# Perceiver block: cross-attention, linear token mixing with FIR branches, mixture-of-experts feed-forward

A Trainium2 kernel in raw Bass, and a series of changes to it. Each change is traced through the code, then its result is given.

The kernel runs one block over 512 tokens as four tiles of 128: cross-attention, a token-mixing stage with three FIR branches, then two shared and eight routed experts. Each expert weight piece lands in `early[:, which, :]` by DMA, the scalar engine's `high` rounds it into one half of a split buffer, and a `low` on the vector engine or gpsimd writes the remainder into the other half. The tensor engine multiplies the split halves, and the routed blocks run as a software pipeline in groups of `GB` = 4 inside a `Fori` on each engine. No framework orders the engines: semaphores such as `ld_raw`, `w_hi`, `w_lo`, `h1_done` and `ye_done` count pieces and products, and the reuse of a buffer waits for such a count.

## The inputs

The reference program's inputs, by name, type and shape:

~~~text
x: float32 [8, 64, 512]
ctx_1024: float32 [8, 512, 512]
L0_xattn_Wg: float32 [512, 512]
L0_xattn_bg: float32 [512]
L0_xattn_Wo: float32 [512, 512]
L0_xattn_bo: float32 [512]
L0_attn_Wq: float32 [512, 512]
L0_attn_Wk: float32 [512, 512]
L0_attn_Wv: float32 [512, 512]
L0_attn_Wb: float32 [4, 512]
L0_attn_conv_q: float32 [512, 4]
L0_attn_conv_k: float32 [512, 4]
L0_attn_conv_v: float32 [512, 4]
L0_attn_fir_s: float32 [4, 128, 3]
L0_attn_fir_m: float32 [4, 128, 15]
L0_attn_fir_l: float32 [4, 128, 63]
L0_attn_gate_w: float32 [4, 5, 512]
L0_attn_gate_b: float32 [4, 5]
L0_attn_log_temp: float32 [4, 1]
L0_attn_eps_param: float32 [4, 1]
L0_attn_norm_w: float32 [128]
L0_attn_Wo: float32 [512, 512]
L0_ffn_gate_w: float32 [8, 512]
L0_ffn_gate_bias: float32 [8]
L0_ffn_w1: float32 [8, 512, 512]
L0_ffn_w3: float32 [8, 512, 512]
L0_ffn_w2: float32 [8, 512, 512]
L0_ffn_sw1: float32 [1024, 512]
L0_ffn_sw3: float32 [1024, 512]
L0_ffn_sw2: float32 [512, 1024]
~~~

## The kernel

This version passes the check below. Parts that the changes do not touch are left out, as marked.

~~~python
from contextlib import ExitStack
import numpy as np
import concourse.bass as bass
from concourse import mybir
P = 128
B, L, D = 8, 64, 512
TK = 512
H, DV = 4, 128
NT = B * L // P
PAIR = P // L
DC = D // P
NTOK = B * L
KS, KM, KL, KC = 3, 15, 63, 4
NE, NSH, FF = 8, 2, 512
NX = NE + NSH
FC = FF // P
LAGS_PE = 16
FIR_PACE = 6
LEVELS = (2, 4, 8, 16, 32)
NPROB = 5
C_CONV = 0
C_FIR = C_CONV + 3 * H * KC
C_NORM = C_FIR + H * (KS + KM + KL)
C_GATE = C_NORM + 1
C_ROUT = C_GATE + DC * 24
NCOL = C_ROUT + DC * NE
R_BO = 0
R_GB = R_BO + D
R_TEMP = R_GB + H * NPROB
R_EPS = R_TEMP + H
R_RB = R_EPS + H
NROW = R_RB + NE
M_ID, M_STRICT, M_INCL, M_L1 = 0, 1, 2, 3
M_BEFORE = M_L1 + 1 + len(LEVELS)
NMASK = M_BEFORE + 1
TOPK = 2
GB = 4
MINB = NTOK * TOPK // P
MAXB = -(-(MINB + NE - 1) // GB) * GB
K_THR = NMASK * P
K_NUM = K_THR + NTOK // P
K_TURN = K_NUM + MAXB
K_SLOT = K_TURN + GB
NCONST = K_SLOT + GB
# ... lines 45 to 47 left out
ALU = mybir.AluOpType
ACT = mybir.ActivationFunctionType
AX = mybir.AxisListType.X
FIRS = ((KS, 0), (KM, KS), (KL, KS + KM))
def perceiver_block(nc, x_in, ctx_in, ctxT_in, wg_in, wox_in, wqkv_in, wod_in, wffn_in, cols_in, rows_in,
                    masks_in, iota_in, bg_in, out):
    with ExitStack() as stack:
        def sb(name, shape, dt=F32, held=stack):
            return held.enter_context(nc.sbuf_tensor(name, shape, dt))
        def sem(name):
            return stack.enter_context(nc.semaphore(name))
# ... lines 59 to 83 left out
        bank = [stack.enter_context(nc.psum_tensor(f"bank{i}", [P, 512], F32)) for i in range(8)]
# ... lines 85 to 108 left out
        def take(n):
            at[0] += n
            assert at[0] <= 1330
            return small[:, at[0] - n:at[0]]
# ... lines 113 to 156 left out
        names = ("pow_wanted", "pow_done", "pool_consts", "xn_ready", "xT_done", "xnT_ready", "y_done", "yT_ready",
# ... lines 158 to 166 left out
                 "plane_done", "plane_ready", "prod_ready", "sh_hi", "sh_lo", "sd_done", "pick_ready", "gx_done",
                 "gx_ready", "hr_done", "hT_hi", "hT_lo", "ye_done", "gw_ready", "ye_hi", "ye_lo", "back_ready",
                 "c_done", "acc_done", "c0_ready", "identr_ready", "rs_ready", "pv_done", "o_kept", "ct_lo", "fir_even", "fir_odd", "firpe_kept", "firpe_added", "diag_ready",
                 "diag_used", "gg_done", "gg_ready", "turn_step", "slots_step", "gate_step", "pick_step", "back_step",
                 "slotg_ready")
        S = {n: sem(n) for n in names}
        for_count = {}
        def signal(ins, s):
            for_count[s.name] = for_count.get(s.name, 0) + 1
            ins.then_inc(s, 1)
            return for_count[s.name]
        def after(eng, ins, s):
            eng.wait_ge(s, signal(ins, s))
        def parts(which, r):
            if which == 0 and r % 2 == 1:
                return xe[:, 1].rearrange("p i c n -> p i (c n)")
            return wsp[:, (2, 3, r % 2)[which]]
        def piece(which, r):
            return parts(which, r).rearrange("p i (c n) -> p i c n", c=DC)
        def fir_diags(n):
            steps = H * len(LEVELS)
            return range(H * LAGS_PE * n // steps, H * LAGS_PE * (n + 1) // steps)
        def expert_of(eng, j):
            return eng.value_load(expert_i[0:1, bass.ds(j, 1)], min_val=0, max_val=NE - 1)
        def first_of_last(eng):
            eng.wait_ge(S["expert_ready"], 1)
            return eng.value_load(expert_i[0:1, MAXB + GB - 1:], min_val=MINB - GB, max_val=MAXB - GB)
        block = stack.enter_context(nc.Block())
        @block.sync
        def _(sp):
            sp.dma_start(x[:, 0], x_in[0]).then_inc(ld_x[0], 16)
            sp.dma_start(consts[:], masks_in).then_inc(ld_masks, 16)
            for t in range(1, NT):
                sp.dma_start(x[:, t], x_in[t]).then_inc(ld_x[t], 16)
            sp.dma_start(wgT, wg_in).then_inc(ld_wg, 16)
            sp.dma_start(cols[:], cols_in).then_inc(ld_cols, 16)
            sp.dma_start(rows[:], rows_in).then_inc(ld_rows, 16)
            sp.dma_start(bgrow, bg_in).then_inc(ld_bg, 16)
            for t in range(NT):
                sp.dma_start(ring[:, t, 0:4096], ctxT_in[t]).then_inc(ld_ctxT[t], 16)
                sp.dma_start(ring[:, t, 4096:8192], ctx_in[t]).then_inc(ld_ctx[t], 16)
                if t == 0:
                    sp.dma_start(wox, wox_in).then_inc(ld_wox, 16)
            sp.wait_ge(S["oT_done"], 1)
            sp.dma_start(ring[:, 0, 0:6144], wqkv_in).then_inc(ld_wqkv, 16)
            sp.dma_start(ring[:, 0, 6144:8192], wod_in).then_inc(ld_wod, 16)
            sp.wait_ge(S["sumsq_done"], 2 * H)
            sp.wait_ge(S["proj_done"], NT)
            def load(which, n, expert):
                if not isinstance(n, int) or n >= 1:
                    sp.wait_ge(w_lo[which], n)
                if isinstance(expert, int):
                    src = wffn_in[expert, :, 2048 * which:2048 * (which + 1)]
                else:
                    src = wffn_in[bass.ds(expert, 1), :, 2048 * which:2048 * (which + 1)]
                    src = src.rearrange("o p n -> (o p) n")
                sp.dma_start(early[:, which, :], src).then_inc(ld_raw[which], 16)
            for e in range(NSH):
                for which in range(3):
                    load(which, e, NE + e)
                    if e == 1 and which == 0:
                        sp.wait_ge(S["xr_lo"], 2 * NT)
                        sp.dma_start(iota[:], iota_in).then_inc(ld_iota, 16)
            last_group = first_of_last(sp)
            def load_block(j):
                expert = expert_of(sp, j)
                for which in range(3):
                    load(which, NSH + j, expert)
            for j in range(3):
                load_block(j)
            with sp.Fori(0, last_group, GB) as done:
                for r in (-2, -1, 0, 1):
                    load_block(done + GB + r + 1)
            load_block(last_group + GB - 1)
            for t in range(NT):
                sp.wait_ge(S["acc_done"], t + 1)
                sp.dma_start(out[t], x[:, t]).then_inc(stored, 16)
            sp.wait_ge(stored, 16 * NT)
        @block.gpsimd
        def _(pool):
            pool.memset(half[:], -0.5).then_inc(S["pool_consts"], 1)
            pool.memset(ones[:], 1.0).then_inc(S["pool_consts"], 1)
            pool.wait_ge(S["pool_consts"], 2)
            def power(n, lo, width):
                pool.wait_ge(S["pow_wanted"], n)
                pool.tensor_tensor(rs_y[:, lo:lo + width], rs_in[:, lo:lo + width], half[:, 0:width],
                                   ALU.pow).then_inc(S["pow_done"], 1)
            for t in range(2 * NT):
                power(t + 1, t % NT, 1)
            power(2 * NT + 1, 0, 32)
            for l in range(len(LEVELS)):
                for h in range(H):
                    if l == 0:
                        pool.wait_ge(S["mt_ready"], h + 1)
                    else:
                        pool.wait_ge(S["yl_done"], H * (l - 1) + h + 1)
                    m = masks[:, M_L1 + 1 + l, :].unsqueeze(1).broadcast_to([P, NT, P])
                    pool.tensor_tensor(lt[:, h].rearrange("p (t n) -> p t n", t=NT),
                                       mt[:, h].rearrange("p (t n) -> p t n", t=NT), m,
                                       ALU.mult).then_inc(S["lt_ready"], 1)
            for h in range(H):
                pool.wait_ge(S["weighted"], NPROB * (h + 1))
                after(pool, pool.tensor_tensor(branch[0][:, h], branch[0][:, h], branch[1][:, h], ALU.add), pool_step)
                after(pool, pool.tensor_tensor(branch[2][:, h], branch[2][:, h], tm[:, h], ALU.add), pool_step)
                after(pool, pool.tensor_tensor(branch[0][:, h], branch[0][:, h], branch[2][:, h], ALU.add), pool_step)
                pool.tensor_tensor(branch[0][:, h], branch[0][:, h], vP[:, h], ALU.add).then_inc(S["o_ready"], 1)
            power(2 * NT + 2, 0, 16)
            for t in range(NT):
                power(2 * NT + 3 + t, t, 1)
            def low(n, r):
                pool.wait_ge(w_hi[2], n + 1)
                split = parts(2, r)
                pool.tensor_tensor(split[:, 1, :], early[:, 2, :], split[:, 0, :].bitcast(F32), ALU.subtract).then_inc(w_lo[2], 1)
            for n in range(NSH + 3):
                low(n, n)
            last_group = first_of_last(pool)
            with pool.Fori(0, last_group, GB) as done:
                for r in (-2, -1, 0, 1):
                    low(NSH + done + GB + r + 1, r + 1)
            low(NSH + last_group + GB - 1, -1)
        @block.tensor
        def _(pe):
            def transpose_tile(layer, t):
                pe.wait_ge(S["xn_ready"], layer * NT + t + 1)
                if layer == 0 and t == 0:
                    pe.wait_ge(ld_masks, 16)
                if t >= 2:
                    pe.wait_ge(S["xnT_ready"], layer * NT + t - 1)
                for c in range(DC):
                    last = pe.transpose(bank[t % 2][:, c * P:(c + 1) * P], xn[:, t, c * P:(c + 1) * P], ident)
                last.then_inc(S["xT_done"], 1)
# ... lines 298 to 340 left out
            def turn_values(t):
                pe.wait_ge(S["o_kept"], t + 1)
                if t >= 1:
                    pe.wait_ge(S["oT_ready"], t)
                for c in range(DC):
                    last = pe.transpose(bank[4][:, c * P:(c + 1) * P], o_b[:, t % 2, c * P:(c + 1) * P], ident)
                last.then_inc(S["oT_done"], 1)
# ... lines 348 to 381 left out
            def sumsq(i):
                pe.wait_ge(S["sq_done"], i + 1)
                for t in range(NT):
                    last = pe.matmul(bank[4][:, 256 + NT * i + t:257 + NT * i + t], sq_b[:, i % 2, t * P:(t + 1) * P],
                                     ones[:, 0:1], start=True, stop=True)
                last.then_inc(S["sumsq_done"], 1)
# ... lines 388 to 413 left out
            def spread(dst, row):
                pick_row = ident_r[0:24, row:row + 1].broadcast_to([24, P])
                pe.wait_ge(S["identr_ready"], 1)
                pe.matmul(dst, pick_row, ct[:, 0, :], start=True, stop=False)
                return pe.matmul(dst, pick_row, ct[:, 1, :], start=False, stop=True)
# ... lines 419 to 511 left out
            for n in range(NT * H):
# ... lines 513 to 515 left out
                pe.matmul(bank[3 + n % 4][:, :], branch[0][:, h, t * P:(t + 1) * P], wod[:, h, :],
                          start=True, stop=True).then_inc(S["m_done"], 1)
            pe.wait_ge(S["weighted"], H * NPROB)
            for t in range(NT):
                transpose_tile(2, t)
            pe.wait_ge(S["x2_done"], NT * H)
            for t in range(NT):
# ... lines 523 to 526 left out
                last.then_inc(S["rout_done"], 1)
            def products(dst, terms, first=True, final=True):
                for n, (lhsT, rhs) in enumerate(terms):
                    last = pe.matmul(dst, lhsT, rhs, start=(first and n == 0), stop=(final and n == len(terms) - 1))
                return last
            def use_piece(which, n, r):
                pe.wait_ge(w_lo[which], n + 1)
                return piece(which, r)
            def shared_up(e, f):
                n = e * FC + f
                if n >= 2:
                    pe.wait_ge(S["prod_ready"], n - 1)
                for j, name in ((0, "h1_done"), (1, "h3_done")):
                    w = use_piece(j, e, 0)
                    fs = slice(f * P, (f + 1) * P)
                    products(bank[2 * (n % 2) + j][:, :],
                             [(w[:, wi, c, fs], xe[:, 0, xi, c, :]) for wi, xi in ((0, 0), (0, 1), (1, 0))
                              for c in range(DC)]).then_inc(S[name], 1)
            def shared_down(e):
                w = use_piece(2, e, e)
                pe.wait_ge(S["sh_lo"], FC * (e + 1))
                for t in range(NT):
                    ts = slice(t * P, (t + 1) * P)
                    last = products(bank[4 + t][:, :],
                                    [(xe[:, 1, hi, f, ts], w[:, wi, f, :]) for f in range(FC)
                                     for hi, wi in ((0, 0), (0, 1), (1, 0))], first=(e == 0), final=False)
                last.then_inc(S["sd_done"], 1)
            pe.wait_ge(S["xr_lo"], 2 * NT)
            shared_up(0, 0)
# ... lines 556 to 573 left out
            for f in range(FC):
                if f == 0:
                    pe.wait_ge(S["sd_done"], 1)
                shared_up(1, f)
            shared_down(1)
# ... lines 579 to 594 left out
            def routed_up(j, r, which, name):
                w = use_piece(which, NSH + j, r)
                bs = slice((r % GB) * P, (r % GB + 1) * P)
                if which == 0:
                    pe.wait_ge(S["fsilu_done"], NSH * FC + j)
                    if r % GB == 0:
                        pe.wait_ge(S["gg_ready"], j + GB)
                else:
                    pe.wait_ge(S["prod_ready"], NSH * FC + j)
                products(bank[which][:, :],
                         [(xe[:, 0, xi, c, bs], w[:, wi, c, :]) for c in range(DC)
                          for xi, wi in ((0, 0), (0, 1), (1, 0))]).then_inc(S[name], 1)
            def turn(j, r):
                pe.wait_ge(S["prod_ready"], NSH * FC + j + 1)
                if not isinstance(j, int) or j >= 1:
                    pe.wait_ge(S["hT_lo"], j)
                for f in range(FC):
                    last = pe.transpose(bank[2][:, f * P:(f + 1) * P], hraw[:, r % 2, f * P:(f + 1) * P], ident)
                last.then_inc(S["hr_done"], 1)
            def routed_down(j, r):
                w = use_piece(2, NSH + j, r)
                pe.wait_ge(S["hT_lo"], j + 1)
                if not isinstance(j, int) or j >= 1:
                    pe.wait_ge(S["ye_lo"], j)
                products(bank[3][:, :],
                         [(hTs[:, r % 2, hi, f * P:(f + 1) * P], w[:, wi, f, :]) for f in range(FC)
                          for hi, wi in ((0, 0), (0, 1), (1, 0))]).then_inc(S["ye_done"], 1)
            def give_back(j, r, final=False):
                pe.wait_ge(S["ye_lo"], j + 1)
                pe.wait_ge(S["back_ready"], j + 1)
# ... lines 625 to 628 left out
                last.then_inc(S["c_done"], 1)
            def step(j, r):
                routed_up(j, r, 0, "h1_done")
                if not isinstance(j, int) or j >= 1:
                    turn(j - 1, r - 1)
                routed_up(j, r, 1, "h3_done")
                if not isinstance(j, int) or j >= 1:
                    routed_down(j - 1, r - 1)
                if not isinstance(j, int):
                    give_back(j - 2, r - 2)
# ... lines 639 to 642 left out
            with pe.Fori(0, last_group, GB) as done:
                J = done + GB
# ... lines 645 to 656 left out
        def _(act):
            def store_xnT(layer, t):
# ... lines 659 to 663 left out
                act.activation(xnT[:, :, t * P:(t + 1) * P], bank[t % 2][:, :].rearrange("p (c n) -> p c n", c=DC),
                               ACT.Copy).then_inc(S["xnT_ready"], 1)
            for t in range(NT):
                store_xnT(0, t)
            def exponentials(t):
                act.wait_ge(S["bias_ready"], t + 1)
                if t >= 2:
                    act.wait_ge(S["pT_done"], t - 1)
                act.activation(probs_b[:, t % 2, :], bank[5 + t % 2][:, :], ACT.Exp, bias=nb[:, t:t + 1],
                               accum_out=sm[:, t:t + 1]).then_inc(S["exp_done"], 1)
            exponentials(0)
            for t in range(NT):
# ... lines 676 to 678 left out
                if t >= 2:
                    act.wait_ge(S["pv_done"], t - 1)
                act.activation(probsT_b[:, t % 2, :], bank[7][:, :], ACT.Copy).then_inc(S["pT_ready"], 1)
                act.wait_ge(S["pv_done"], t + 1)
                act.wait_ge(S["rs_ready"], t + 1)
# ... lines 684 to 689 left out
            def gate_exp(n):
                act.wait_ge(S["gate_exp_wanted"], n)
                if n == 1:
                    after(act, act.activation(itemp, rows[:, R_TEMP:R_TEMP + H], ACT.Exp, scale=-1.0), act_step)
                    act.activation(beta, lg[:, :, 20:24], ACT.Exp, scale=-1.0).then_inc(S["gate_exp_done"], 1)
                else:
                    act.activation(gt, gt, ACT.Exp).then_inc(S["gate_exp_done"], 1)
# ... lines 697 to 721 left out
            act.wait_ge(S["ct_done"], 1)
            act.activation(ct[:, 0, :], bank[3][0:24, :], ACT.Copy).then_inc(S["ct_ready"], 1)
            for h in range(H):
                act.wait_ge(S["t1_done"], h + 1)
                act.activation(tm[:, h], bank[h][:, :], ACT.Copy).then_inc(S["t1_ready"], 1)
            for l in range(len(LEVELS)):
                for h in range(H):
                    n = H * l + h
                    act.wait_ge(S["yl_done"], n + 1)
                    if l >= 1:
                        act.wait_ge(S["z_done"], n - H + 1)
                    act.activation(yy[:, h], bank[n % 3][:, :], ACT.Copy).then_inc(S["yl_ready"], 1)
                    for k in fir_diags(n):
                        hh, lag = k // LAGS_PE, k % LAGS_PE + 1
# ... lines 736 to 740 left out
                        if lag == LAGS_PE:
                            act.wait_ge(S["diag_used"], k + 1)
                            act.wait_ge(S["kk_done"], H)
                            act.activation(kbP[:, hh], bank[7][:, :], ACT.Copy).then_inc(S["firpe_kept"], 1)
            for h in range(H):
                act.wait_ge(S["u_done"], h + 1)
                act.wait_ge(S["zt_done"], H * len(LEVELS))
                act.activation(yy[:, h], bank[h][:, :], ACT.Copy).then_inc(S["u_ready"], 1)
            for h in range(H):
                act.wait_ge(S["o_done"], h + 1)
                act.activation(tm[:, h], bank[4 + h][:, :], ACT.Copy).then_inc(S["d_ready"], 1)
            for h in range(H):
                act.wait_ge(S["o_ready"], h + 1)
                if h >= 2:
                    act.wait_ge(S["osum_done"], h - 1)
                act.activation(sq2[:, h % 2, :], branch[0][:, h], ACT.Square).then_inc(S["osq_ready"], 1)
            def high(which, n, r):
                act.wait_ge(ld_raw[which], 16 * (n + 1))
                act.activation(parts(which, r)[:, 0, :], early[:, which, :], ACT.Copy).then_inc(w_hi[which], 1)
            act.wait_ge(S["o_done"], H)
            high(0, 0, 0)
            high(1, 0, 0)
            act.wait_ge(S["osum_done"], H)
            act.wait_ge(S["m_done"], NT * H)
            for t in range(NT):
                act.wait_ge(S["xn_ready"], 2 * NT + t + 1)
                act.activation(xnr[:, 0, t, :], xn[:, t, :], ACT.Copy).then_inc(S["xr_hi"], 1)
                store_xnT(2, t)
                act.wait_ge(S["xnT_ready"], 2 * NT + t + 1)
                act.activation(xe[:, 0, 0, :, t * P:(t + 1) * P], xnT[:, :, t * P:(t + 1) * P],
                               ACT.Copy).then_inc(S["xr_hi"], 1)
            high(2, 0, 0)
            high(2, 1, 1)
            act.wait_ge(S["rexp_wanted"], 1)
            act.activation(rl, rl, ACT.Exp).then_inc(S["rexp_done"], 1)
            def silu_of(n, b):
                act.wait_ge(S["h1_done"], n + 1)
                if not isinstance(n, int) or n >= 1:
                    act.wait_ge(S["prod_ready"], n)
                else:
                    act.wait_ge(S["xr_lo"], 2 * NT)
                act.activation(sil[:], bank[b][:, :], ACT.Silu).then_inc(S["fsilu_done"], 1)
            for e in range(NSH):
                for f in range(FC):
                    n = e * FC + f
                    silu_of(n, 2 * (n % 2))
                    act.wait_ge(S["prod_ready"], n + 1)
                    if e == 1:
                        act.wait_ge(S["sd_done"], 1)
                    act.activation(xe[:, 1, 0, f, :], hraw[:, n % 2, :], ACT.Copy).then_inc(S["sh_hi"], 1)
                if e == 0:
                    act.wait_ge(S["h1_done"], FC)
                    high(0, 1, 0)
                    act.wait_ge(S["h3_done"], FC)
                    high(1, 1, 1)
            def high_up(j, r, which):
                if which == 1:
                    act.wait_ge(S["h3_done"], NSH * FC + j)
                elif isinstance(j, int) and j == 1:
                    act.wait_ge(S["sd_done"], NSH)
                else:
                    act.wait_ge(S["h1_done"], NSH * FC + (0 if isinstance(j, int) and j == 0 else j - 1))
                high(which, NSH + j, r)
            def high_down(j, r):
                if isinstance(j, int) and j < NSH:
                    act.wait_ge(S["sd_done"], j + 1)
                else:
                    act.wait_ge(S["ye_done"], j - 1)
                high(2, NSH + j, r)
            high_up(0, 0, 0)
            high_up(0, 0, 1)
            high_down(0, 0)
            def keep_gathered(J):
                for u in range(2 * DC):
                    act.wait_ge(S["gx_done"], 2 * DC // GB * J + u + 1)
                    act.activation(xe[:, 0, u % 2, u // 2, :], bank[2 + u % 2][:, :],
                                   ACT.Copy).then_inc(S["gx_ready"], 1)
                act.wait_ge(S["gg_done"], J + GB)
                if not isinstance(J, int):
                    act.wait_ge(S["gw_ready"], J)
                act.activation(gg, bank[2][:, 0:GB * 2 * NE], ACT.Copy).then_inc(S["gg_ready"], GB)
            def turned(j, r):
                act.wait_ge(S["hr_done"], j + 1)
                if not isinstance(j, int):
                    act.wait_ge(S["ye_done"], j - 1)
                act.activation(hTs[:, r % 2, 0, :], bank[2][:, :], ACT.Copy).then_inc(S["hT_hi"], 1)
            def gated_output(j, r):
                act.wait_ge(S["ye_done"], j + 1)
                act.wait_ge(S["gw_ready"], j + 1)
                if not isinstance(j, int):
                    act.wait_ge(S["c_done"], j - 1)
                act.activation(yes[:, r % 2, 0, :], bank[3][:, :], ACT.Copy,
                               scale=gw[:, r % GB:r % GB + 1]).then_inc(S["ye_hi"], 1)
            def step(j, r, more=True):
                silu_of(NSH * FC + j, 0)
                if not isinstance(j, int) or j >= 1:
                    turned(j - 1, r - 1)
                if more:
                    high_up(j + 1, r + 1, 0)
                    high_up(j + 1, r + 1, 1)
                if not isinstance(j, int) or j >= 1:
                    gated_output(j - 1, r - 1)
                if more:
                    high_down(j + 1, r + 1)
            last_group = first_of_last(act)
            keep_gathered(0)
            for j in range(2):
                step(j, j)
            with act.Fori(0, last_group, GB) as done:
                J = done + GB
                step(J - 2, -2)
                step(J - 1, -1)
                keep_gathered(J)
                step(J, 0)
                step(J + 1, 1)
            step(last_group + GB - 2, -2)
            step(last_group + GB - 1, -1, more=False)
# ... lines 858 to 860 left out
        def _(dve):
            pow_count = [0]
            def do(ins):
                after(dve, ins, dve_step)
# ... lines 865 to 872 left out
            def begin_norm(t):
                do(dve.bn_stats(stats[:, t, :], x[:, t, :]))
                do(dve.bn_aggr(mv[:, t, :], stats[:, t, :]))
                dve.tensor_scalar(rs_in[:, t:t + 1], mv[:, t, 1:2], 1e-5, None, ALU.add).then_inc(S["pow_wanted"], 1)
            def end_norm(layer, t):
                rsqrt(rq[:, t:t + 1], t, 1)
                if layer >= 1:
                    dve.wait_ge(S["xT_done"], (layer - 1) * NT + t + 1)
                dve.tensor_scalar(xn[:, t, :], x[:, t, :], mv[:, t, 0:1], rq[:, t:t + 1], ALU.subtract,
                                  ALU.mult).then_inc(S["xn_ready"], 1)
# ... lines 883 to 904 left out
            def score_bias(t):
                dve.wait_ge(S["s_done"], t + 1)
                do(dve.tensor_reduce(mx[:, t:t + 1], bank[5 + t % 2][:, :], AX, ALU.max))
                do(dve.tensor_tensor(mc[:, t:t + 1], mx[:, t:t + 1], c0s[:, t:t + 1], ALU.add))
                dve.tensor_tensor(nb[:, t:t + 1], c0s[:, t:t + 1], mc[:, t:t + 1],
                                  ALU.subtract).then_inc(S["bias_ready"], 1)
            def add_projection(t):
                dve.wait_ge(S["proj_done"], t + 1)
                after(dve, dve.tensor_tensor(x[:, t, :], x[:, t, :], bank[2 + t % 2][:, :], ALU.add), S["x1_done"])
                begin_norm(t)
            def normalise(t):
                dve.wait_ge(S["exp_done"], t + 1)
                dve.reciprocal(rsm[:, t:t + 1], sm[:, t:t + 1]).then_inc(S["rs_ready"], 1)
# ... lines 918 to 936 left out
            def over_tokens(ap, n):
                return ap.unsqueeze(1).broadcast_to([P, NT, n])
            gth = gt.rearrange("p t (h n) -> p (t h) n", h=H)
            spreadm = gtm.unsqueeze(2).broadcast_to([P, NT * H, NPROB])
            def gating_1():
                dve.wait_ge(S["gate_done"], NT)
                after(dve, dve.tensor_copy(lg, bank[3][:, 0:24 * NT].rearrange("p (t n) -> p t n", t=NT)),
                      S["gate_exp_wanted"])
# ... lines 945 to 969 left out
            def lagged(dst, src, w, lag):
                d = dst.rearrange("p (b l) -> p b l", b=B)[:, :, lag:L]
                s = src.rearrange("p (b l) -> p b l", b=B)[:, :, 0:L - lag]
                return dve.scalar_tensor_tensor(out=d, in0=s, scalar=w, in1=d, op0=ALU.mult, op1=ALU.add)
            def fir_steps(step, heads):
                n = 0
                dve.wait_ge(S["xT_done"], 2 * NT)
                for h in heads:
                    dve.wait_ge(S["silu_done"], h + 1)
                    for i, (taps, off) in enumerate(FIRS):
                        w0 = C_FIR + h * (KS + KM + KL) + off
                        for lag in range(taps):
                            if i == 2 and 1 <= lag <= LAGS_PE:
                                continue
                            if n:
                                dve.wait_ge(step, n)
                            w = cols[:, w0 + taps - 1 - lag:w0 + taps - lag]
                            if lag == 0:
                                ins = dve.tensor_scalar(branch[i][:, h], vP[:, h], w, None, ALU.mult)
                            else:
                                ins = lagged(branch[i][:, h], vP[:, h], w, lag)
                            ins.then_inc(step, 1)
                            n += 1
                            yield
# ... lines 994 to 996 left out
            def fir(n):
                for _ in range(n):
                    for stream in streams:
                        next(stream, None)
            def add_fir_pe(h):
                dve.wait_ge(S["firpe_kept"], h + 1)
                dve.wait_ge(*fir_end[h])
                d, src = (v.rearrange("p (b l) -> p b l", b=B)[:, :, 1:] for v in (branch[2][:, h], kbP[:, h]))
                dve.tensor_tensor(d, d, src, ALU.add).then_inc(S["firpe_added"], 1)
# ... lines 1006 to 1042 left out
            for h in range(H):
                if h == 0:
                    dve.wait_ge(S["ct_ready"], 1)
                    dve.tensor_tensor(ct[:, 1, :], bank[3][0:24, :], ct[:, 0, :].bitcast(F32),
                                      ALU.subtract).then_inc(S["ct_lo"], 1)
                    fir(2)
                dve.wait_ge(S["kb_done"], h + 1)
                dve.tensor_tensor(kbP[:, h], kP[:, h], bank[5 + h % 3][:, :], ALU.mult).then_inc(S["kb_ready"], 1)
            for h in range(H):
# ... lines 1052 to 1064 left out
                do(dve.tensor_tensor(t3, mt[:, h].rearrange("p (t n) -> p t n", t=NT), m1, ALU.mult))
                dve.tensor_tensor(t3, eye, t3, ALU.subtract).then_inc(S["tt1_ready"], 1)
            for h in range(H):
                dve.wait_ge(S["at_done"], h + 1)
# ... lines 1069 to 1077 left out
            for l in range(len(LEVELS)):
                for h in range(H):
                    fir(FIR_PACE)
                    n = H * l + h
                    if l < len(LEVELS) - 1:
                        dve.wait_ge(S["z_done"], n + 1)
                        dve.tensor_tensor(tm[:, h], tm[:, h], bank[3 + 2 * (h % 2)][:, :],
                                          ALU.subtract).then_inc(S["t_upd"], 1)
                    dve.wait_ge(S["zt_done"], n + 1)
                    dve.tensor_tensor(tt[:, h], tt[:, h], bank[4 + 2 * (h % 2)][:, :],
                                      ALU.subtract).then_inc(S["tt_upd"], 1)
            fir(10 ** 6)
            for h in range(H):
                add_fir_pe(h)
            dve.wait_ge(S["firpe_added"], H)
            for h in range(H):
                for i, dst in enumerate((branch[0], branch[1], branch[2], tm, vP)):
                    if i == 3:
                        dve.wait_ge(S["d_ready"], h + 1)
                    dve.wait_ge(S["bc_done"], h * NPROB + i + 1)
                    dve.tensor_tensor(dst[:, h], dst[:, h], bank[(h * NPROB + i) % 4][:, :],
                                      ALU.mult).then_inc(S["weighted"], 1)
            def low(which, n, r):
                dve.wait_ge(w_hi[which], n + 1)
                split = parts(which, r)
                dve.tensor_tensor(split[:, 1, :], early[:, which, :], split[:, 0, :].bitcast(F32), ALU.subtract).then_inc(w_lo[which], 1)
            dve.wait_ge(S["osum_done"], H)
            after(dve, dve.tensor_scalar(rs_in[:, 0:16], bank[7][:, 0:16], 1.0 / DV, 1e-5, ALU.mult, ALU.add),
                  S["pow_wanted"])
            rsqrt(orr, 0, 16)
            for t in range(NT):
                for h in range(H):
                    n = t * H + h
                    dve.wait_ge(S["m_done"], n + 1)
                    after(dve, dve.scalar_tensor_tensor(out=x[:, t, :], in0=bank[3 + n % 4][:, :],
# ... lines 1113 to 1115 left out
                if t >= 1:
                    end_norm(2, t - 1)
            low(0, 0, 0)
            end_norm(2, NT - 1)
            low(1, 0, 0)
            for t in range(NT):
                ts = slice(t * P, (t + 1) * P)
                dve.wait_ge(S["xr_hi"], 2 * t + 1)
                dve.tensor_tensor(xnr[:, 1, t, :], xn[:, t, :], xnr[:, 0, t, :].bitcast(F32),
                                  ALU.subtract).then_inc(S["xr_lo"], 1)
                dve.wait_ge(S["xr_hi"], 2 * t + 2)
                dve.tensor_tensor(xe[:, 0, 1, :, ts], xnT[:, :, ts], xe[:, 0, 0, :, ts].bitcast(F32),
                                  ALU.subtract).then_inc(S["xr_lo"], 1)
            dve.wait_ge(S["rout_done"], NT)
            after(dve, dve.tensor_copy(rl, bank[4][:, 0:NT * NE].rearrange("p (t n) -> p t n", t=NT)), S["rout_read"])
            do(dve.tensor_reduce(mx, rl, AX, ALU.max))
            def per_tile(ap):
                return ap.unsqueeze(2).broadcast_to([P, NT, NE])
            after(dve, dve.tensor_tensor(rl, rl, per_tile(mx), ALU.subtract), S["rexp_wanted"])
            for e in range(NE):
                do(dve.memset(prio[:, e:e + 1], float(NE - e)))
            dve.wait_ge(S["rexp_done"], 1)
            do(dve.tensor_reduce(sm, rl, AX, ALU.add))
# ... lines 1139 to 1150 left out
            def product(n, r, b):
                dve.wait_ge(S["fsilu_done"], n + 1)
                dve.wait_ge(S["h3_done"], n + 1)
                dve.tensor_tensor(hraw[:, r % 2, :], sil[:], bank[b][:, :], ALU.mult).then_inc(S["prod_ready"], 1)
            def shared_hidden(n):
                if n >= 2:
                    dve.wait_ge(S["sh_lo"], n - 1)
                product(n, n, 2 * (n % 2) + 1)
                dve.wait_ge(S["sh_hi"], n + 1)
                dve.tensor_tensor(xe[:, 1, 1, n % FC, :], hraw[:, n % 2, :], xe[:, 1, 0, n % FC, :].bitcast(F32),
                                  ALU.subtract).then_inc(S["sh_lo"], 1)
            shared_hidden(0)
            do(dve.tensor_tensor(gated, sel, rl, ALU.mult))
# ... lines 1164 to 1203 left out
            def find_owners(J):
                def own(ins, n):
                    ins.then_inc(S["turn_step"], 1)
                    dve.wait_ge(S["turn_step"], J + n)
                own(dve.tensor_scalar(turn_numbers, turn_numbers, float(GB), None, ALU.add), 1)
                own(dve.tensor_tensor(owner4, end.unsqueeze(1).broadcast_to([P, GB, NE]),
                                      turn_numbers.unsqueeze(2).broadcast_to([P, GB, NE]), ALU.is_le), 2)
                own(dve.tensor_reduce(expert4, owner4, AX, ALU.add), 3)
                own(dve.tensor_tensor(owner4, expert4.unsqueeze(2).broadcast_to([P, GB, NE]),
                                      nums[:, 0:NE].unsqueeze(1).broadcast_to([P, GB, NE]), ALU.is_equal), 4)
            def make_gate(j, r):
                if r % GB == 0:
                    dve.wait_ge(S["gg_ready"], j + GB)
                b = r % GB
                dve.tensor_tensor(gw2, gg[:, 2 * NE * b:2 * NE * (b + 1)].rearrange("p (i n) -> p i n", i=2),
                                  owner4[:, (r + 2) % GB, :].unsqueeze(1).broadcast_to([P, 2, NE]),
                                  ALU.mult).then_inc(S["gate_step"], 1)
                dve.wait_ge(S["gate_step"], j + 1)
                dve.tensor_reduce(gw[:, b:b + 1], gw2.rearrange("p i n -> p (i n)"), AX,
                                  ALU.add).then_inc(S["gw_ready"], 1)
            dve.wait_ge(ld_iota, 16)
            def make_pick(J, tiles):
                if 0 in tiles:
                    if not isinstance(J, int):
                        dve.wait_ge(S["gg_done"], J)
                    dve.tensor_scalar(slotg, slotg, -float(GB * P), None, ALU.add).then_inc(S["slotg_ready"], GB)
                    dve.wait_ge(S["slotg_ready"], J + GB)
                for t in tiles:
                    dve.tensor_scalar(pick[:, t, :], iota[:], slotg[:, 0, t:t + 1], None,
                                      ALU.is_equal).then_inc(S["pick_step"], 1)
                for t in tiles:
                    dve.wait_ge(S["pick_step"], J + t + 1)
                    dve.scalar_tensor_tensor(out=pick[:, t, :], in0=iota[:], scalar=slotg[:, 1, t:t + 1],
                                             in1=pick[:, t, :].bitcast(F32), op0=ALU.is_equal,
                                             op1=ALU.add).then_inc(S["pick_ready"], 1)
            def next_slots(J):
                dve.tensor_scalar(slots, slots, float(GB * P), None, ALU.add).then_inc(S["slots_step"], GB)
            def begin_back(J, r):
                if not isinstance(J, int):
                    dve.wait_ge(S["c_done"], J + r - 1)
                if r in (-2, 0):
                    dve.wait_ge(S["slots_step"], J + GB)
                dve.tensor_scalar(back[:, r % 2, :], planes[:, 0, :], slots[:, (r + 2) % GB:(r + 2) % GB + 1], None,
                                  ALU.is_equal).then_inc(S["back_step"], 1)
            def end_back(J, r):
                dve.wait_ge(S["back_step"], J + r + 1)
                dve.scalar_tensor_tensor(out=back[:, r % 2, :], in0=planes[:, 1, :],
                                         scalar=slots[:, (r + 2) % GB:(r + 2) % GB + 1],
                                         in1=back[:, r % 2, :].bitcast(F32), op0=ALU.is_equal,
                                         op1=ALU.add).then_inc(S["back_ready"], 1)
            def turned(j, r):
                dve.wait_ge(S["hT_hi"], j + 1)
                dve.tensor_tensor(hTs[:, r % 2, 1, :], bank[2][:, :], hTs[:, r % 2, 0, :].bitcast(F32),
                                  ALU.subtract).then_inc(S["hT_lo"], 1)
            def gated_output(j, r):
                dve.wait_ge(S["ye_hi"], j + 1)
                dve.scalar_tensor_tensor(out=yes[:, r % 2, 1, :], in0=bank[3][:, :], scalar=gw[:, r % GB:r % GB + 1],
                                         in1=yes[:, r % 2, 0, :].bitcast(F32), op0=ALU.mult,
                                         op1=ALU.subtract).then_inc(S["ye_lo"], 1)
            def step(J, r, more=True, picks=False):
                j = J + r
                if not isinstance(j, int) or j >= 1:
                    turned(j - 1, r - 1)
                if not isinstance(j, int):
                    dve.wait_ge(S["hr_done"], j - 1)
                product(NSH * FC + j, r, 1)
                if more:
                    low(0, NSH + j + 1, r + 1)
                if picks:
                    make_pick(J, (2 * r + 4,))
                make_gate(j, r)
                if more:
                    low(1, NSH + j + 1, r + 1)
                if not isinstance(j, int) or j >= 1:
                    gated_output(j - 1, r - 1)
                if picks:
                    make_pick(J, (2 * r + 5,))
                begin_back(J, r)
                end_back(J, r)
            make_pick(0, (0, 1, 2, 3))
            low(0, 1, 0)
            low(1, 1, 1)
            for n in range(FC, 2 * FC):
                shared_hidden(n)
            low(0, NSH, 0)
            low(1, NSH, 0)
            last_group = first_of_last(dve)
            find_owners(0)
            next_slots(0)
            for j in range(2):
                step(0, j)
            with dve.Fori(0, last_group, GB) as done:
                J = done + GB
                find_owners(J)
                next_slots(J)
                step(J, -2, picks=True)
                step(J, -1, picks=True)
                step(J, 0)
                step(J, 1)
            find_owners(last_group + GB)
            next_slots(last_group + GB)
            step(last_group + GB, -2)
            step(last_group + GB, -1, more=False)
            turned(last_group + GB - 1, -1)
            gated_output(last_group + GB - 1, -1)
            dve.wait_ge(S["c_done"], last_group + GB)
            for t in range(NT):
                dve.tensor_tensor(x[:, t, :], x[:, t, :], bank[4 + t][:, :], ALU.add).then_inc(S["acc_done"], 1)
def kernel(**inputs):
# ... lines 1313 to 1315 left out
    def chunks(w):
        return w.reshape(-1, P, w.shape[1]).transpose(1, 0, 2).reshape(P, -1)
# ... lines 1318 to 1357 left out
    args = [nc.dram_tensor(k, v.shape, mybir.dt.from_np(v.dtype), kind="ExternalInput").ap() for k, v in arrays.items()]
    args.append(nc.dram_tensor("out", (NT, P, D), F32, kind="ExternalOutput").ap())
# ... lines 1360 to 1363 left out
~~~

## The check

Each version is built for the chip and then run in the instruction-level simulator with its race detector on. The run must end, and the outputs must be finite and agree with the reference within bounds. A version can fail by a data race (a PSUM bank conflict among them), a semaphore race, a deadlock, NaN or inf, wrong values, a read of memory that it has not written, or a refusal by the build. The simulator fills memory that was never written with NaN and refuses most reads of bytes that still belong to an earlier tile.

## Change 1, to the kernel above

~~~diff
--- before.py
+++ after.py
@@ -1268,21 +1268,15 @@
                     dve.wait_ge(S["hr_done"], j - 1)
                 product(NSH * FC + j, r, 1)
                 if more:
-                    low(0, NSH + j + 1, r + 1)
-                if picks:
-                    make_pick(J, (2 * r + 4,))
-                make_gate(j, r)
-                if more:
                     low(1, NSH + j + 1, r + 1)
+                begin_back(J, r)
                 if not isinstance(j, int) or j >= 1:
                     gated_output(j - 1, r - 1)
-                if picks:
-                    make_pick(J, (2 * r + 5,))
-                begin_back(J, r)
+                low(2, NSH + j, r)
                 end_back(J, r)
             make_pick(0, (0, 1, 2, 3))
-            low(0, 1, 0)
             low(1, 1, 1)
+            low(2, 1, 1)
             for n in range(FC, 2 * FC):
                 shared_hidden(n)
             low(0, NSH, 0)
@@ -1296,8 +1290,10 @@
                 J = done + GB
                 find_owners(J)
                 next_slots(J)
-                step(J, -2, picks=True)
-                step(J, -1, picks=True)
+                step(J, -2)
+                make_pick(J, (0, 1))
+                step(J, -1)
+                make_pick(J, (2, 3))
                 step(J, 0)
                 step(J, 1)
             find_owners(last_group + GB)
~~~

The change takes the `low(0, ...)` and `make_gate` calls out of the vector engine's `step`, removes `low(0, 1, 0)`, adds `low(2, ...)` calls, and moves `begin_back` and the picks. Two things are to be checked: whether `w_lo[0]` and `w_lo[2]` each advance once per split piece, and whether `gw` is written and `gw_ready` signalled before each `gated_output` uses them.

gpsimd still runs `for n in range(NSH + 3): low(n, n)`. Its call for n = 1 waits for `w_hi[2]` at 2 and writes `wsp[:, 1, 1]`. The new `low(2, 1, 1)` on the vector engine waits for the same count and writes the same bytes. `w_hi[2]` at 2 implies gpsimd's split of piece 0, through `w_lo[2]` at 1 and the second load, but says nothing of its split of piece 1. The two writes are unordered, and `w_lo[2]` counts piece 1 twice. The first count already meets the `w_lo[2]` wait of `load(2, 2, ...)`, though the other subtract may still read `early[:, 2, :]`.

`w_lo[0]` lacks piece 1: only `low(0, 0, 0)` runs before `shared_up(1, f)` wants 2, so that product would stall.

For `gw`, `make_gate` is the only printed code that writes it or signals `gw_ready`, and no call of it is left. The scalar engine's `gated_output` would wait forever for 1.

Both stalls come later. `low(2, 1, 1)` stands before the `shared_hidden` loop and the routed steps, and its wait depends on neither, so the doubled write is met first.

Verdict: it fails with a data race.

Result: the version failed with a data race.

~~~text
RaceCondition: Single-core race (core 0)
WRITE(wsp) without proper synchronization with prior op WRITE(wsp) which is Pool instruction #59, but this WRITE is only synchronized with Pool instructions through #58.
Prior Instruction I-472 :  PL TensorTensor wait:S[w_hi2]>=2 out=[dt.float32r@wsp_set+6144:[[16384, 128], [1, 2048]]] in=[dt.float32@early_set+4096:[[6144, 128], [1, 2048]], dt.float32@wsp_set+4096:[[16384, 128], [1, 2048]]] op=AluOpType.subtract  update:S[w_lo2]++1
Current Instruction I-4852 : DVE TensorTensor wait:S[w_hi2]>=2 out=[dt.float32r@wsp_set+6144:[[16384, 128], [1, 2048]]] in=[dt.float32@early_set+4096:[[6144, 128], [1, 2048]], dt.float32@wsp_set+4096:[[16384, 128], [1, 2048]]] op=AluOpType.subtract  update:S[w_lo2]++1
~~~

## Change 2, to the kernel above

~~~diff
--- before.py
+++ after.py
@@ -177,12 +177,10 @@
             return for_count[s.name]
         def after(eng, ins, s):
             eng.wait_ge(s, signal(ins, s))
-        def parts(which, r):
-            if which == 0 and r % 2 == 1:
-                return xe[:, 1].rearrange("p i c n -> p i (c n)")
-            return wsp[:, (2, 3, r % 2)[which]]
+        def slot_of(which, r):
+            return (2, 3, r % 2)[which]
         def piece(which, r):
-            return parts(which, r).rearrange("p i (c n) -> p i c n", c=DC)
+            return wsp[:, slot_of(which, r)].rearrange("p i (c n) -> p i c n", c=DC)
         def fir_diags(n):
             steps = H * len(LEVELS)
             return range(H * LAGS_PE * n // steps, H * LAGS_PE * (n + 1) // steps)
@@ -275,8 +273,9 @@
                 power(2 * NT + 3 + t, t, 1)
             def low(n, r):
                 pool.wait_ge(w_hi[2], n + 1)
-                split = parts(2, r)
-                pool.tensor_tensor(split[:, 1, :], early[:, 2, :], split[:, 0, :].bitcast(F32), ALU.subtract).then_inc(w_lo[2], 1)
+                slot = slot_of(2, r)
+                pool.tensor_tensor(wsp[:, slot, 1, :], early[:, 2, :], wsp[:, slot, 0, :].bitcast(F32),
+                                   ALU.subtract).then_inc(w_lo[2], 1)
             for n in range(NSH + 3):
                 low(n, n)
             last_group = first_of_last(pool)
@@ -537,7 +536,7 @@
                 if n >= 2:
                     pe.wait_ge(S["prod_ready"], n - 1)
                 for j, name in ((0, "h1_done"), (1, "h3_done")):
-                    w = use_piece(j, e, 0)
+                    w = use_piece(j, e, e)
                     fs = slice(f * P, (f + 1) * P)
                     products(bank[2 * (n % 2) + j][:, :],
                              [(w[:, wi, c, fs], xe[:, 0, xi, c, :]) for wi, xi in ((0, 0), (0, 1), (1, 0))
@@ -756,7 +755,8 @@
                 act.activation(sq2[:, h % 2, :], branch[0][:, h], ACT.Square).then_inc(S["osq_ready"], 1)
             def high(which, n, r):
                 act.wait_ge(ld_raw[which], 16 * (n + 1))
-                act.activation(parts(which, r)[:, 0, :], early[:, which, :], ACT.Copy).then_inc(w_hi[which], 1)
+                act.activation(wsp[:, slot_of(which, r), 0, :], early[:, which, :],
+                               ACT.Copy).then_inc(w_hi[which], 1)
             act.wait_ge(S["o_done"], H)
             high(0, 0, 0)
             high(1, 0, 0)
@@ -790,16 +790,11 @@
                     act.activation(xe[:, 1, 0, f, :], hraw[:, n % 2, :], ACT.Copy).then_inc(S["sh_hi"], 1)
                 if e == 0:
                     act.wait_ge(S["h1_done"], FC)
-                    high(0, 1, 0)
+                    high(0, 1, 1)
                     act.wait_ge(S["h3_done"], FC)
                     high(1, 1, 1)
             def high_up(j, r, which):
-                if which == 1:
-                    act.wait_ge(S["h3_done"], NSH * FC + j)
-                elif isinstance(j, int) and j == 1:
-                    act.wait_ge(S["sd_done"], NSH)
-                else:
-                    act.wait_ge(S["h1_done"], NSH * FC + (0 if isinstance(j, int) and j == 0 else j - 1))
+                act.wait_ge(S[("h1_done", "h3_done")[which]], NSH * FC + j)
                 high(which, NSH + j, r)
             def high_down(j, r):
                 if isinstance(j, int) and j < NSH:
@@ -1099,8 +1094,9 @@
                                       ALU.mult).then_inc(S["weighted"], 1)
             def low(which, n, r):
                 dve.wait_ge(w_hi[which], n + 1)
-                split = parts(which, r)
-                dve.tensor_tensor(split[:, 1, :], early[:, which, :], split[:, 0, :].bitcast(F32), ALU.subtract).then_inc(w_lo[which], 1)
+                slot = slot_of(which, r)
+                dve.tensor_tensor(wsp[:, slot, 1, :], early[:, which, :], wsp[:, slot, 0, :].bitcast(F32),
+                                  ALU.subtract).then_inc(w_lo[which], 1)
             dve.wait_ge(S["osum_done"], H)
             after(dve, dve.tensor_scalar(rs_in[:, 0:16], bank[7][:, 0:16], 1.0 / DV, 1e-5, ALU.mult, ALU.add),
                   S["pow_wanted"])
@@ -1223,7 +1219,7 @@
                                   ALU.add).then_inc(S["gw_ready"], 1)
             dve.wait_ge(ld_iota, 16)
             def make_pick(J, tiles):
-                if 0 in tiles:
+                if tiles[0] == 0:
                     if not isinstance(J, int):
                         dve.wait_ge(S["gg_done"], J)
                     dve.tensor_scalar(slotg, slotg, -float(GB * P), None, ALU.add).then_inc(S["slotg_ready"], GB)
@@ -1260,7 +1256,7 @@
                 dve.scalar_tensor_tensor(out=yes[:, r % 2, 1, :], in0=bank[3][:, :], scalar=gw[:, r % GB:r % GB + 1],
                                          in1=yes[:, r % 2, 0, :].bitcast(F32), op0=ALU.mult,
                                          op1=ALU.subtract).then_inc(S["ye_lo"], 1)
-            def step(J, r, more=True, picks=False):
+            def step(J, r, more=True):
                 j = J + r
                 if not isinstance(j, int) or j >= 1:
                     turned(j - 1, r - 1)
@@ -1269,19 +1265,15 @@
                 product(NSH * FC + j, r, 1)
                 if more:
                     low(0, NSH + j + 1, r + 1)
-                if picks:
-                    make_pick(J, (2 * r + 4,))
                 make_gate(j, r)
                 if more:
                     low(1, NSH + j + 1, r + 1)
                 if not isinstance(j, int) or j >= 1:
                     gated_output(j - 1, r - 1)
-                if picks:
-                    make_pick(J, (2 * r + 5,))
                 begin_back(J, r)
                 end_back(J, r)
             make_pick(0, (0, 1, 2, 3))
-            low(0, 1, 0)
+            low(0, 1, 1)
             low(1, 1, 1)
             for n in range(FC, 2 * FC):
                 shared_hidden(n)
@@ -1296,8 +1288,10 @@
                 J = done + GB
                 find_owners(J)
                 next_slots(J)
-                step(J, -2, picks=True)
-                step(J, -1, picks=True)
+                make_pick(J, (0, 1))
+                step(J, -2)
+                make_pick(J, (2, 3))
+                step(J, -1)
                 step(J, 0)
                 step(J, 1)
             find_owners(last_group + GB)
~~~

The change keeps every w1 piece in `wsp[:, 2]` instead of alternating with `xe[:, 1]`, simplifies the wait in `high_up`, and builds the picks in pairs before `step(J, -2)` and `step(J, -1)`. Two things are to be checked: whether `pick` and `slotg` are rewritten only after the previous group's gather, and whether `high(0, ...)` refills `wsp[:, 2]` only after its last reader.

`make_pick(J, (0, 1))` has `tiles[0] == 0`, so it waits for `gg_done` at J, shifts `slotg` once, and waits for `slotg_ready` at J + 4. The pair (2, 3) follows on the same engine and shifts nothing. `keep_gathered` expects `gg_done` at J + 4 for group J, so J marks the previous group's gather. The vector engine has already passed this point: the previous group's `make_gate` at r = 0 waited for `gg_ready` at J, which the scalar engine signals after that group's eight `gx_done` counts and `gg_done` at J. The earlier picks therefore add no stall, and `pick_step` meets J + 1 to J + 4.

Every w1 piece now uses `wsp[:, 2]`. `high(0, 1, 1)` waits for `h1_done` at 4, all of shared expert 0. `high_up(j, r, 0)` waits for 8 + j, and `routed_up(j - 1, ...)`, or for j = 0 the last `shared_up(1, f)`, supplies exactly that count on its last product. The Trainium skill (PSUM — Partial Sum Buffer) says matmuls complete in program order, so the whole read is over.

In `step(j, r)` this wait stands after `silu_of(NSH * FC + j, 0)`, which already needed `h1_done` at 9 + j, so it closes no circle.

Verdict: it passes the check.

Result: the version passed the check.

## Change 3, on top of change 2

~~~diff
--- before.py
+++ after.py
@@ -178,7 +178,7 @@
         def after(eng, ins, s):
             eng.wait_ge(s, signal(ins, s))
         def slot_of(which, r):
-            return (2, 3, r % 2)[which]
+            return (2, 0)[r % 2] if which == 0 else (3, 1)[which - 1]
         def piece(which, r):
             return wsp[:, slot_of(which, r)].rearrange("p i (c n) -> p i c n", c=DC)
         def fir_diags(n):
~~~

The change makes `slot_of` alternate w1 between `wsp[:, 2]` and `wsp[:, 0]` and place every w2 piece in `wsp[:, 1]`, leaving all calls and waits as they are. Two things are to be checked: whether `wsp[:, 0]` is free whenever an odd w1 piece is written, and whether each `high(2, ...)` follows the last read of the previous w2 piece in `wsp[:, 1]`.

`high(0, 1, 1)` now writes `wsp[:, 0]`, where `slot_of` no longer sends any w2 piece. Later odd w1 pieces wait in `high_up` for `h1_done` at 8 + j, which covers `routed_up(j - 1, ...)` and so the slot's previous reader two pieces back. The w1 slots are safe.

For w2, `high(2, 0, 0)` and `high(2, 1, 1)` stand next to each other on the scalar engine, and both now target `wsp[:, 1]`. The second waits only for `ld_raw[2]` at 32. That load needs `w_lo[2]` at 1, meaning gpsimd has split piece 0, not that anyone has multiplied it. gpsimd's `low(1, 1)` then waits for `w_hi[2]` at 2 and overwrites `wsp[:, 1, 1]`.

`shared_down(0)` reads piece 0 after `w_lo[2]` at 1 and `sh_lo` at 4. Neither count follows gpsimd's second split, so the term with `wi` = 1 reads `wsp[:, 1, 1]` unordered against that write. The rounded half has been handed to piece 1 as well. `high_down(0, 0)` repeats the fault by waiting for `sd_done` at 1 instead of the second shared product, but it comes later.

Verdict: it fails with a data race.

Result: the version failed with a data race.

~~~text
RaceCondition: Single-core race (core 0)
READ(wsp) without proper synchronization with prior op WRITE(wsp) which is Pool instruction #59, but this READ is only synchronized with Pool instructions through #58.
Prior Instruction I-472 :  PL TensorTensor wait:S[w_hi2]>=2 out=[dt.float32r@wsp_set+6144:[[16384, 128], [1, 2048]]] in=[dt.float32@early_set+4096:[[6144, 128], [1, 2048]], dt.float32@wsp_set+4096:[[16384, 128], [1, 2048]]] op=AluOpType.subtract  update:S[w_lo2]++1
Current Instruction I-1818 :  PE Matmult out=[dt.float32@bank4_set:[[512, 128], [1, 512]]] in=[dt.float32r@wsp_set+6144:[[16384, 128], [1, 512]], dt.float32r@xe_set+4096:[[8192, 128], [1, 128]]] start_tensor_calc=False stop_tensor_calc=False tile_size=(128, 128) tile_position=(0, 0) 
~~~

## Change 4, on top of change 2

~~~diff
--- before.py
+++ after.py
@@ -835,8 +835,7 @@
                     high_up(j + 1, r + 1, 1)
                 if not isinstance(j, int) or j >= 1:
                     gated_output(j - 1, r - 1)
-                if more:
-                    high_down(j + 1, r + 1)
+                high_down(j, r)
             last_group = first_of_last(act)
             keep_gathered(0)
             for j in range(2):
@@ -1122,6 +1121,8 @@
                 dve.wait_ge(S["xr_hi"], 2 * t + 2)
                 dve.tensor_tensor(xe[:, 0, 1, :, ts], xnT[:, :, ts], xe[:, 0, 0, :, ts].bitcast(F32),
                                   ALU.subtract).then_inc(S["xr_lo"], 1)
+            low(2, 0, 0)
+            low(0, 1, 1)
             dve.wait_ge(S["rout_done"], NT)
             after(dve, dve.tensor_copy(rl, bank[4][:, 0:NT * NE].rearrange("p (t n) -> p t n", t=NT)), S["rout_read"])
             do(dve.tensor_reduce(mx, rl, AX, ALU.max))
~~~

The change replaces the guarded `high_down(j + 1, r + 1)` in the scalar engine's `step` with `high_down(j, r)` and adds `low(2, 0, 0)` and `low(0, 1, 1)` on the vector engine before the router's softmax. Two things are to be checked: whether `w_hi[2]` and `w_lo[2]` advance once per w2 piece, and whether `w_hi[0]` can reach 2 before `rexp_wanted` is signalled.

`high_down(0, 0)` still runs before the steps, and `step(0, 0)` now calls it again: the rounding call for piece 2 runs twice and raises `w_hi[2]` to 4 before any call for piece 3. On the split side, gpsimd's loop still calls `low(0, 0)`, which waits for `w_hi[2]` at 1 and writes `wsp[:, 0, 1]`. The vector engine's new `low(2, 0, 0)` waits for the same count and writes the same bytes. Neither engine waits for the other's `w_lo[2]` increment, so the two writes are unordered, and piece 0 counts twice. The first count also lets the sync engine load piece 1 over `early[:, 2, :]` while the other subtract may be reading it.

`w_hi[0]` stands at 1 when the new `low(0, 1, 1)` asks for 2. The second rounding, `high(0, 1, 1)`, lies after the scalar engine's `act.wait_ge(S["rexp_wanted"], 1)`. The vector engine signals `rexp_wanted` only after that `low`, so those two engines would hold each other.

The doubled write needs only `high(2, 0, 0)`, which precedes that wait, and `low(2, 0, 0)` stands ahead of `low(0, 1, 1)`. The race is met first.

Verdict: it fails with a data race.

Result: the version failed with a data race.

~~~text
RaceCondition: Single-core race (core 0)
WRITE(wsp) without proper synchronization with prior op WRITE(wsp) which is DVE instruction #618, but this WRITE is only synchronized with DVE instructions through #608.
Prior Instruction I-4703 : DVE TensorTensor wait:S[w_hi2]>=1 out=[dt.float32r@wsp_set+2048:[[16384, 128], [1, 2048]]] in=[dt.float32@early_set+4096:[[6144, 128], [1, 2048]], dt.float32@wsp_set:[[16384, 128], [1, 2048]]] op=AluOpType.subtract  update:S[w_lo2]++1
Current Instruction I-470 :  PL TensorTensor wait:S[w_hi2]>=1 out=[dt.float32r@wsp_set+2048:[[16384, 128], [1, 2048]]] in=[dt.float32@early_set+4096:[[6144, 128], [1, 2048]], dt.float32@wsp_set:[[16384, 128], [1, 2048]]] op=AluOpType.subtract  update:S[w_lo2]++1
~~~
